# A change to a kernel

A Trainium2 kernel in raw Bass. Each change is traced through the code before it is run; then its result is given, and at the end why.

## The inputs

From the reference program:

~~~python
kernel_name = 'mk_hybrid_d2_jaxref_r8_8602c6'
~~~

The reference program's inputs, by name, type and shape:

~~~text
L0_attn_a_x: float32 [1, 2048, 128]
L0_attn_a_Wq: float32 [128, 512]
L0_attn_a_Wk: float32 [128, 512]
L0_attn_a_Wv: float32 [128, 128]
L0_attn_a_Wg: float32 [128, 128]
L0_attn_a_Wgk1: float32 [128, 16]
L0_attn_a_Wgk2: float32 [16, 512]
L0_attn_a_bgk2: float32 [512]
L0_attn_a_Wo: float32 [128, 128]
L0_attn_a_gnw: float32 [32]
L0_attn_b_Lambda: float32 [64]
L0_attn_b_log_dt: float32 [1]
L0_attn_b_B: float32 [64, 128]
L0_attn_b_C: float32 [128, 64]
L0_attn_b_D: float32 [128]
L0_ffn_w1_w: float32 [512, 128]
L0_ffn_w1_s: float32 [512]
L0_ffn_w2_w: float32 [512, 128]
L0_ffn_w2_s: float32 [512]
L0_ffn_h1_w: float32 [512, 512]
L0_ffn_h1_s: float32 [512]
L0_ffn_h2_w: float32 [512, 512]
L0_ffn_h2_s: float32 [512]
L0_ffn_w3_w: float32 [128, 512]
L0_ffn_w3_s: float32 [128]
L1_attn_a_W_dkv: float32 [128, 32]
L1_attn_a_W_uk: float32 [32, 512]
L1_attn_a_W_uv: float32 [32, 512]
L1_attn_a_W_dq: float32 [128, 64]
L1_attn_a_W_uq: float32 [64, 512]
L1_attn_a_W_qr: float32 [64, 256]
L1_attn_a_W_kr: float32 [128, 32]
L1_attn_a_W_out: float32 [512, 128]
L1_attn_a_idx_wq: float32 [128, 256]
L1_attn_a_idx_wk: float32 [128, 64]
L1_attn_a_idx_w: float32 [4]
L1_attn_a_raw_delta: float32 [16]
L1_attn_b_W_q: float32 [128, 128]
L1_attn_b_b_q: float32 [128]
L1_attn_b_W_k: float32 [128, 128]
L1_attn_b_b_k: float32 [128]
L1_attn_b_W_v: float32 [128, 128]
L1_attn_b_b_v: float32 [128]
L1_attn_b_W_o: float32 [128, 128]
L1_attn_b_b_o: float32 [128]
L1_ffn_w_gate: int32 [384, 128]
L1_ffn_w_up: int32 [384, 128]
L1_ffn_w_down: int32 [128, 384]
~~~

## The kernel

This version passes the check below. Parts that the changes do not touch are left out, as marked.

~~~python
from contextlib import ExitStack
import numpy as np
import concourse.bass as bass
from concourse import mybir
F32 = mybir.dt.float32
F32R = mybir.dt.float32r
I32 = mybir.dt.int32
U32 = mybir.dt.uint32
ALU = mybir.AluOpType
ACT = mybir.ActivationFunctionType
P = 128
T = 2048
C = 512
# ... lines 14 to 16 left out
LN0 = 2
# ... lines 18 to 22 left out
KTOP, LW = 96, 64
# ... lines 24 to 30 left out
WIN = LW + GQ
# ... lines 32 to 39 left out
NM2 = HID2 // P
LH, LDK = 16, 8
INT_SCALE = float(np.float32(1.0 / 127.0))
def shape_tables():
# ... lines 44 to 46 left out
    t["center"] = (np.eye(P) - 1.0 / P).astype(f32)
# ... lines 48 to 59 left out
    half = DR // 2
# ... lines 61 to 77 left out
    first = np.broadcast_to(x < LW, (P, WIN))
    t["score_mask"] = np.where(np.concatenate([own, near], 1), 0, NEG).astype(f32)
    t["score_mask_first"] = np.where(np.concatenate([own, first], 1), 0, NEG).astype(f32)
# ... lines 81 to 89 left out
class Steps:
# ... lines 91 to 97 left out
    def did(self, ins):
        self.k += 1
        ins.then_inc(self.sem, 1)
        self.eng.wait_ge(self.sem, self.base + self.loop + self.k)
def hybrid_kernel(nc, d, out):
    with ExitStack() as ctx:
# ... lines 104 to 112 left out
        xn = sb("xn", [P, T])
# ... lines 114 to 117 left out
        ident, center, mean_col = (load(n) for n in ("ident", "center", "mean_col"))
# ... lines 119 to 146 left out
        def part(*shape, parts=P):
# ... lines 148 to 163 left out
        eG = [part(GH, P) for _ in range(2)]
        qg = [part(GH, P) for _ in range(2)]
        emG, kI, kIT, AT = (part(GH, P) for _ in range(4))
        assert at[0] == ARENA_0
        gWq, gWk, Wm = part(GH * GDK), part(GH * GDK), part(GH, GDK)
        zb = [part(GH, P) for _ in range(2)]
        decay = [part(GH, P) for _ in range(2)]
        cum = [part(GH, P) for _ in range(2)]
        og_sig = part(C)
        vt = [part(P) for _ in range(2)]
        S, S_in = [part(P) for _ in range(2)], part(P)
# ... lines 175 to 178 left out
        gate = part(T)
# ... lines 180 to 192 left out
        o_sq = [part(C) for _ in range(2)]
        o_cols = [part(C // P * GH, GDV) for _ in range(2)]
        at[0] = ARENA_0 + 18 * 512
        o_sd = part(2, C // P * GH)
# ... lines 197 to 240 left out
        i_gated, i_sq, i_sd, i_gate = over("int_gated", [NM2, C]), over("int_sq", [C]), over("int_sd", [C]), over("int_gate", [2, C // 2])
# ... lines 242 to 244 left out
        i_part, lk = over("int_part", [C // 2]), over("lin_keys", [4, P])
        KV_sb, lv = over("lin_keys_x_values", [2 * P]), over("lin_keys_values", [4, 2 * P])
        qf, lq, rd = (place(n, early_offset + 4 * a, shape) for n, a, shape in (
# ... lines 248 to 250 left out
        gate_f, up_f, down_f = (w[:].bitcast(F32) for w in (gate_w, up_w, down_w))
# ... lines 252 to 276 left out
        ln_centered, ln_squared, ln_var, ln_sd, ln_diag, ln_inv, ln_applied = (
            sem("ln_" + n) for n in ("centered", "squared", "var", "sd", "diagonal", "inverse_spread", "applied"))
        dve_step, act_step, pool_step = sem("dve_step"), sem("act_step"), sem("pool_step")
        LOADS = {
            s_tab: ["ident", "center", "mean_col", "ones", "cols", "Wgk1", "Wgk2"],
# ... lines 282 to 298 left out
        (f_w, f_x_hi, f_x, f_up, f_silu, f_gated, f_gated_hi, f_a, f_hid, f_gelu, f_gelu_hi, f_lo, f_down) = (
            sem("ffn_" + n) for n in (
                "weights_rounded", "x_hi", "x_split", "up", "silu", "gated", "gated_hi", "gated_split", "hidden",
                "gelu", "gelu_hi", "gelu_split", "down"))
# ... lines 303 to 312 left out
            sem("index_" + n) for n in ("scores", "relu", "first_head", "head_added", "picked", "permuted", "ready"))
        fixed_rows = sem("fixed_rows")
        gathered = [[sem(f"gathered{b}_{g}") for g in range(NG)] for b in range(2)]
        q_loaded, a_q = sem("queries_loaded"), sem("queries_regrouped")
        v_loaded = [sem(f"local_values_loaded{b}") for b in range(2)]
        (a_gt, a_gts, a_s, a_max, a_exp_s, a_pt, a_pts, a_pv, a_rsum, a_pn, a_otc, a_y, a_x) = (
            sem("attn_" + n) for n in (
                "rows_turned", "rows_rotated", "scores", "max", "probs", "probs_turned",
                "probs_copied", "values", "sum_inverted", "probs_normed", "out_copied", "projected",
                "added"))
        (l_q, l_qr, l_qf, l_W, l_m, l_mc, l_den, l_rd, l_qn, l_y) = (
            sem("lin_" + n) for n in (
                "q", "q_relu", "q_features", "weights_ready", "merged", "merged_copied", "den",
                "den_inverse", "q_normed", "projected"))
        e_up, e_sig, e_a, e_down, e_x, e_kv, e_lk, e_lv, e_KVs, e_KV = (
            sem("tail_" + n) for n in (
                "up", "gate", "gated", "down", "added", "kv", "keys", "values", "keys_x_values",
                "keys_x_values_added"))
        (n_w, n_x_hi, n_x, n_up, n_silu, n_gated, n_gated_hi, n_a, n_down) = (
            sem("int_" + n) for n in ("weights_ready", "x_hi", "x_split", "up", "silu", "gated", "gated_hi",
                                      "gated_split", "down"))
        stored = sem("stored")
        ATTN_LAG = 4
        PICK_SLOTS = NG * NT - 13
# ... lines 337 to 343 stand in the diff
        def pieces_at(s):
            return [(c, s - s0) for c, s0 in PIECE_SLOT.items() if 0 <= s - s0 < NPIECE]
        def piece_ends_at(s):
            return pieces_at(s - 1)
# ... lines 348 to 376 stand in the diff
            return KTOP if i == 0 else i * P + P - LW
        def index_units(i):
            W = index_width(i)
            return [(s0, min(C, W - s0), h) for s0 in range(0, W, C) for h in range(NIH)]
        UNITS_BEFORE = [sum(len(index_units(k)) for k in range(i)) for i in range(NT + 1)]
        N_ROUNDS = JG // 8
        def heads_added(u):
            return u - (u + NIH - 1) // NIH
        SUMS = [[((i, "sum", u), w + 60) for u, (_, w, _) in enumerate(index_units(i))] for i in range(NT)] + [[]]
        PICKS = [[((i, "mask", 0), 190)] +
                 [((i, what, r), index_width(i) + 60) for r in range(N_ROUNDS) for what in ("max", "index", "drop")
                  if (what, r) != ("drop", N_ROUNDS - 1)] +
                 [((i, "turn", 0), 100), ((i, "rows", 0), 100)] for i in range(NT)]
        def cost(todo):
            return sum(c for _, c in todo)
        def spread(todo, first, last):
            run, total = 0, cost(todo)
            for step, c in todo:
                SLOT_STEPS[int(first + (last - first) * run / total) + (step[1] == "rows")].append(step)
                run += c
        SLOT_STEPS = [[] for _ in range(SLOTS)]
        spread(SUMS[FRONT], 0, 1)
        start, per_slot = 1, (cost(sum(SUMS[FRONT + 1:] + PICKS[FRONT:], []))) / (PICK_SLOTS - 1)
# ... lines 400 to 411 left out
        def regroups(s):
            i, at_ = divmod(s - ATTN_LAG, NG)
# ... lines 414 to 425 left out
        LNT, X_LIN = 4 * L_INT0, 4 * L_TOPK + 4
        LNF = LNT + 2 * len(GROUP_TILES)
        NORMS = ((L_GLA, 0), (L_GLA, 1), (L_FFN0, 0), (L_FFN0, 1), (L_SSM, 0), (L_FFN1, 0), (L_SSM, 1), (L_FFN1, 1),
                 (L_TOPK, 0), (L_TOPK, 1))
        SVC_ACT = {0: ("center", 2), 1: ("columns", 2), 2: ("gate", 1), 3: ("center", 3), 4: ("columns", 3),
                   5: ("squares", 0), 6: ("gate", 2), 8: ("center", 4), 9: ("columns", 4), 10: ("squares", 1),
                   11: ("gate", 3), 12: ("squares", 2), 13: ("center", 5), 14: ("columns", 5)}
# ... lines 433 to 442 left out
        def _(sp):
# ... lines 444 to 519 left out
            for s in range(SLOTS):
# ... lines 521 to 532 left out
                i, at_ = divmod(s - ATTN_LAG, NG)
# ... lines 534 to 545 left out
        def _(pool):
            steps = Steps(pool, pool_step)
# ... lines 548 to 550 left out
            def gla():
                def out_gate(c):
                    pool.wait_ge(g_gs, c + 1)
                    pool.tensor_tensor(chunk(gate, c), chunk(gate, c), og_sig, ALU.mult).then_inc(g_gate, 1)
# ... lines 555 to 563 left out
            def x_round(R, which=(0, 1)):
                k, r = HALVES[R]
                for u in which:
                    pool.wait_ge(ln_applied, LN0 + norm_index(k, r) + u + 1)
                    if R > 0:
                        pool.wait_ge(f_up, 8 * R)
                    pool.tensor_copy(x_hi[:, u, :], xn[:, (2 * r + u) * C:(2 * r + u + 1) * C]).then_inc(f_x_hi, 1)
# ... lines 571 to 606 left out
        def _(pe):
            def mm(out_, lhsT, rhs, start=True, stop=True, **kw):
                return pe.matmul(out_, lhsT, rhs, start=start, stop=stop, **kw)
            def norm_center(k, r, which=(0, 1)):
                for u in which:
                    n = norm_index(k, r) + u
                    pe.wait_ge(x_ready, n + 1)
                    pe.wait_ge(ln_applied, LN0 + n - 1)
                    mm(bank[4 + u], center[:], chunk(x, 2 * r + u)).then_inc(ln_centered, 1)
            def norm_var(k, r, which=(0, 1)):
                for u in which:
                    pe.wait_ge(ln_squared, norm_index(k, r) + u + 1)
                    mm(bank[6 + u], ones[:], chunk(xn, 2 * r + u)).then_inc(ln_var, 1)
            def center_chunk(n, o_):
                pe.wait_ge(x_ready, n + 1)
                mm(o_, center[:], chunk(x, n % 4)).then_inc(ln_centered, 1)
# ... lines 623 to 644 left out
            def gla():
                def merge_gates():
                    strip = P // GH
                    for h in range(GH):
                        rows_ = slice(h * strip, (h + 1) * strip)
                        mm(bank[h][:, 0:P], Wgk1[rows_, :], Wgk2[rows_, :], tile_position=(h * strip, 0)).then_inc(t_wm, 1)
                def logits(m, o_):
                    pe.wait_ge(ln_applied, LN0 + m * P // C + 1)
                    for h in range(GH):
                        last = mm(o_[:, h * P:h * P + P], Wm[:, h, :], xn[:, m * P:(m + 1) * P])
                    last.then_inc(g_z, 1)
                def out_gate(c, o_):
                    mm(o_, gWg[:], chunk(xn, c)).then_inc(g_og, 1)
                def keys(n):
                    tokens = xn[:, n * P:(n + 1) * P]
# ... lines 660 to 662 left out
                    mm(bank[2][:, 0:P], tokens, gWv[:]).then_inc(g_v, 1)
                    for h in range(GH):
                        last = mm(bank[1][:, h * P:h * P + P], gWk[:, h * GDK:(h + 1) * GDK], tokens)
                    last.then_inc(g_proj, 1)
                def queries(n):
                    tokens = xn[:, n * P:(n + 1) * P]
# ... lines 669 to 671 left out
                    for h in range(GH):
                        last = mm(bank[0][:, h * P:h * P + P], gWq[:, h * GDK:(h + 1) * GDK], tokens)
                    last.then_inc(g_proj, 1)
                def act_service_read(i):
                    name, c = SVC_ACT.get(i, ("", 0))
                    if name == "center":
# ... lines 678 to 684 left out
                def act_service(i):
                    name, c = SVC_ACT.get(i, ("", 0))
                    if name == "center":
# ... lines 688 to 694 left out
                def dve_service_read(i):
                    name, c = SVC_DVE.get(i, ("", 0))
                    if name == "spread":
                        pe.wait_ge(ln_applied, LN0 + c + 1)
# ... lines 699 to 710 left out
                def tile(i, u):
# ... lines 712 to 730 left out
                    if i == 0:
                        pe.wait_ge(g_ogx, 1)
                        pe.wait_ge(ln_applied, LN0 + 2)
# ... lines 734 to 746 left out
                    for h in range(GH):
                        mm(bank[3][GDV * h:GDV * h + GDV, 0:P], vt[u][:, GDV * h:GDV * h + GDV], AT[:, h, :],
                           stop=False, tile_position=(0, GDV * h), skip_group_check=True)
                    for half in range(2):
# ... lines 751 to 755 left out
                        for h in range(GH):
                            last = mm(bank[3][GDV * h:GDV * h + GDV, lo_:hi_], S[half][:, GDV * h:GDV * h + GDV],
                                      qg[u][:, h, lo_:hi_], start=False, stop=True, tile_position=(0, GDV * h),
                                      skip_group_check=True)
# ... lines 760 to 772 left out
                pe.wait_ge(ln_applied, LN0 + 1)
# ... lines 774 to 778 left out
            def ffn_up(R, j):
                u, m = divmod(j, NM)
# ... lines 781 to 796 left out
            def ffn_half(R):
# ... lines 798 to 855 left out
                if R < 3:
                    k, r = HALVES[R + 1]
                    for u in range(2):
                        ffn_up(R + 1, u)
                        pe.wait_ge(ln_applied, LN0 + norm_index(k, r) + u + 1)
# ... lines 861 to 868 left out
            def ssm_in(r):
                pe.wait_ge(s_ssm, N_SSM)
                for u in range(2):
                    pe.wait_ge(ln_applied, LN0 + norm_index(L_SSM, r) + u + 1)
                    mm(bank[4 + u][0:64, :], sBT[:], chunk(xn, 2 * r + u)).then_inc(ss_u, 1)
# ... lines 874 to 876 left out
            def merge_weights():
                pe.wait_ge(t_w, 64)
                pe.wait_ge(ln_applied, LN0 + norm_index(L_TOPK, 0) + 2)
# ... lines 880 to 898 left out
            def piece(c, k):
                name, o_, tokens = PIECES[k], piece_bank(c, k), xn[:, c * C:(c + 1) * C]
                if c < FRONT:
                    if NPIECE * c + k >= 4:
                        bank_released(*divmod(NPIECE * c + k - 4, NPIECE))
# ... lines 904 to 907 left out
                if name == "ik":
                    pe.wait_ge(ln_applied, LN0 + 4 * L_TOPK + c + 1)
                    last = mm(o_, Wik[:], tokens)
                elif name[:2] == "iq":
                    h = int(name[2])
                    last = mm(o_, Wiq[:, h * P:(h + 1) * P], tokens)
                elif name == "cq":
                    last = mm(o_[0:DCQ, :], Wdq[:], tokens)
                elif name == "raw":
                    last = mm(o_[0:ROW, :], Wkeys[:], tokens)
# ... lines 918 to 931 left out
            def topk_front():
# ... lines 933 to 939 left out
                pe.wait_ge(ln_applied, LN0 + 4 * L_TOPK + 4)
# ... lines 941 to 967 left out
            def index_turn(i):
# ... lines 969 to 973 left out
                for tq in range(4):
                    last = mm(turned_rows[JG * tq:JG * tq + JG, :], idx_f, ident[:, tq:P:4],
                              tile_position=(0, JG * tq), skip_group_check=True)
# ... lines 977 to 1010 left out
            def values(n):
# ... lines 1012 to 1017 left out
                mm(o_, Vloc[b][:, g, :], PTl[n % 2], True, False, skip_group_check=True)
                for j in range(4):
                    last = mm(o_[:, j * w:(j + 1) * w], G[b][:, g * 4 + j, 2 * DR:ROW],
                              PTg[n % 2][:, j * w:(j + 1) * w], False, True, skip_group_check=True)
                last.then_inc(a_pv, 1)
            def out_project(i):
                pe.wait_ge(a_otc, NG * (i + 1))
                for h in range(NH):
                    last = mm(score_bank(NG * i + NG - 1)[:, 3 * P:4 * P], Muv[:, h, :], OT[i % 2][:, h, :], h == 0, h == NH - 1,
                              skip_group_check=True)
# ... lines 1028 to 1053 left out
            def tail_released(g, k):
                (name, n), L = TAIL[g][k], 2 * g + TAIL[g][k][1]
                if name == "center":
                    pe.wait_ge(ln_applied, LN0 + LNT + L + 1)
                elif name == "var":
                    pe.wait_ge(ln_sd, LNT + L + 1)
                elif name == "unit":
                    pe.wait_ge(e_a, UNITS_OF[g] + n + 1)
                elif name == "down":
                    pe.wait_ge(e_x, g + 1)
                elif name == "kv":
                    pe.wait_ge(e_lv, KV_OF[g] + n + 1)
                elif name == "lq":
                    pe.wait_ge(l_qr, n + 1)
                else:
                    pe.wait_ge(e_KV, g + 1)
            def tail_step(g, k):
                (name, n), o_, L = TAIL[g][k], tail_bank(g, k), 2 * g + TAIL[g][k][1]
                tokens = tail_tokens(g, name, n)
                W, before = tokens.stop - tokens.start, TAIL_STEPS.index((g, k)) - 2
                if g == LASTG:
                    if k >= 4:
                        tail_released(g, k - 4)
                elif before >= 0:
                    tail_released(*TAIL_STEPS[before])
                else:
                    bank_released(NCH - 1, NPIECE + before)
                if name == "center":
                    if n == 0:
                        pe.wait_ge(a_x, sum(GROUP_TILES[g]))
                    else:
                        pe.wait_ge(e_x, g + 1)
                    mm(o_[:, 0:W], center[:], x[:, tokens]).then_inc(ln_centered, 1)
                elif name == "var":
# ... lines 1088 to 1108 stand in the diff
                    last.then_inc(e_kv, 1)
                elif name == "lq":
                    pe.wait_ge(ln_applied, LN0 + LNT + 2 * n + 2)
                    mm(o_, lWqT[:], xn[:, tokens]).then_inc(l_q, 1)
                else:
                    if g == LASTG:
                        pe.wait_ge(e_KV, NCH - 1)
                        mm(o_[:, 0:2 * P], ident[:], KV_sb, True, False, skip_group_check=True)
                    pe.wait_ge(e_lk, KV_OF[g] + 2)
                    for j in range(4):
                        for o2, w_, r_ in ((o_[:, 0:P], lv[:, j, P:2 * P], lk[:, j, :]), (o_[:, P:2 * P], lk[:, j, :], ones[:])):
                            last = mm(o2, w_, r_, g != LASTG and j == 0, j == 3, skip_group_check=True)
                    last.then_inc(e_KVs, 1)
            def last_chunk():
                pe.wait_ge(a_x, NT)
# ... lines 1124 to 1131 stand in the diff
                mm(bank[4], lWqT[:], xn[:, (NCH - 1) * C:NCH * C]).then_inc(l_q, 1)
            def last_stages():
                def den(c):
                    pe.wait_ge(l_qf, c + 1)
                    mm(bank[c], KVm[:, 1, :], chunk(qf, c)).then_inc(l_den, 1)
                def merge():
                    pe.wait_ge(l_qr, NCH)
                    mm(bank[4][:, 0:P], KVm[:, 0, :], lWoT[:]).then_inc(l_m, 1)
                def project(c):
                    if c == 0:
                        pe.wait_ge(l_mc, 1)
                    if c >= 2:
                        pe.wait_ge(x_ready, X_LIN + c - 1)
                    pe.wait_ge(l_qn, c + 1)
                    mm(bank[4 + c % 2], merged, chunk(qf, c)).then_inc(l_y, 1)
                def centered(c):
                    pe.wait_ge(x_ready, X_LIN + c + 1)
                    if c >= 2:
                        pe.wait_ge(l_rd, c - 1)
                    mm(bank[(6, 7, 0, 1)[c]], center[:], chunk(x, c)).then_inc(ln_centered, 1)
                def variance(c):
                    pe.wait_ge(ln_squared, LNF + c + 1)
                    if c < 2:
# ... lines 1155 to 1158 left out
                def unit(j):
                    c, m = divmod(j, NM2)
                    if j == 0:
                        pe.wait_ge(x_ready, X_LIN + NCH)
                    elif j == 1:
                        pe.wait_ge(ln_applied, LN0 + LNF + 2)
# ... lines 1165 to 1172 left out
                def down(c):
                    if c < 2:
                        pe.wait_ge(ln_applied, LN0 + LNF + c + 3)
                    else:
                        pe.wait_ge(x_ready, X_LIN + NCH + c - 1)
                    for kk in range(NM2):
                        pe.wait_ge(n_a, NM2 * c + kk + 1)
                        w, at_ = down_w[:, kk * P:kk * P + P], c % 2 * NM2 + kk
                        mm(bank[c % 2], w, a_hi[:, at_, :], kk == 0, False)
                        last = mm(bank[c % 2], w, a_lo[:, at_, :], False, kk == NM2 - 1)
# ... lines 1183 to 1199 left out
                unit(0)
                variance(3)
                for j in range(1, NCH * NM2):
                    unit(j)
                    if j % NM2 == 1 and j > NM2:
                        down(j // NM2 - 1)
                down(NCH - 1)
# ... lines 1207 to 1216 left out
        def _(act):
            steps = Steps(act, act_step)
            fn = nc.scalar.activation
            def center_square(n, o_):
# ... lines 1221 to 1223 left out
                fn(chunk(xn, n % 4), o_, ACT.Copy)
                fn(sq[:, n % 2, :], o_, ACT.Square).then_inc(ln_squared, 1)
            def inverse_columns(n, o_):
# ... lines 1227 to 1229 left out
                steps.did(fn(sd_col[:, n % 2, :], o_[:, 0:C // P], ACT.Ln, bias=eps_col))
                fn(sd_col[:, n % 2, :], sd_col[:, n % 2, :], ACT.Exp, scale=-0.5).then_inc(ln_sd, 1)
            def gla_rms(c, o_):
# ... lines 1233 to 1235 left out
                steps.did(fn(o_sd[:, c % 2, :], o_[:, 0:C // P * GH], ACT.Ln, bias=eps_col))
                fn(o_sd[:, c % 2, :], o_sd[:, c % 2, :], ACT.Exp, scale=-0.5).then_inc(g_rms, 1)
# ... lines 1238 to 1240 left out
            def gla_square(i):
                c, j = divmod(i, C // P)
# ... lines 1243 to 1246 left out
            def gla():
                def gate_log(m):
# ... lines 1249 to 1251 left out
                    steps.did(fn(decay[m % 2], zb[m % 2], ACT.Abs))
                    steps.did(fn(decay[m % 2], decay[m % 2], ACT.Exp, scale=-1.0))
                    fn(decay[m % 2], decay[m % 2], ACT.Ln, bias=one_col).then_inc(g_ln, 1)
                def out_gate(c, o_):
# ... lines 1256 to 1259 left out
                    fn(og_sig, o_, ACT.Exp, scale=-1.0).then_inc(g_ogx, 1)
                    act.wait_ge(g_ogx, c + 1)
                    steps.did(fn(og_sig, og_sig, ACT.Ln, bias=one_col))
                    fn(og_sig, og_sig, ACT.Exp, scale=-1.0).then_inc(g_gs, 1)
                def prepare(n, u):
# ... lines 1265 to 1268 left out
                    fn(eG[u], cum[u], ACT.Exp, scale=1.0 / 16)
                    fn(emG, cum[u], ACT.Exp, scale=-1.0 / 16).then_inc(g_exp, 1)
# ... lines 1271 to 1273 left out
                def service(i):
                    name, c = SVC_ACT.get(i, ("", 0))
                    if name == "center":
# ... lines 1277 to 1310 left out
            def norm_square(k, r, which=(0, 1)):
                for u in which:
                    act.wait_ge(ln_centered, norm_index(k, r) + u + 1)
                    fn(chunk(xn, 2 * r + u), bank[4 + u], ACT.Square).then_inc(ln_squared, 1)
            def norm_spread(k, r, which=(0, 1)):
                if (k, r) != (L_TOPK, 1) and which != (0,):
                    act.preload_act_table_set("natural_log_exp_and_others")
                for u in which:
                    act.wait_ge(ln_var, norm_index(k, r) + u + 1)
                    own = chunk(xn, 2 * r + u)
                    steps.did(fn(own, bank[6 + u], ACT.Ln, scale=1.0 / P, bias=eps_col))
                    fn(own, own, ACT.Exp, scale=-0.5).then_inc(ln_sd, 1)
            def ffn_half(R):
                for j in range(2 * NM):
# ... lines 1325 to 1327 left out
                    fn(f_silu_sb[:, j % 2, :], bank[2 * (j % 2)], ACT.Silu, scale=w1s[:, j % NM:j % NM + 1])\
# ... lines 1329 to 1338 left out
                if R == 0:
                    act.wait_ge(s_ssm, N_SSM)
                    fn(a_exp, lam[:], ACT.Exp)
                    fn(a_dt, log_dt[:], ACT.Exp).then_inc(ss_a, 1)
                    act.wait_ge(ss_a, 2)
                    fn(a_dec, a_neg, ACT.Exp, scale=-1.0).then_inc(ss_a, 1)
                act.preload_act_table_set("gelu_and_others")
                for q in range(4 * NM):
# ... lines 1347 to 1352 left out
                    fn(f_full[:, q % 4, :], bank[m], ACT.Gelu, scale=sc[:, m:m + 1]).then_inc(f_gelu, 1)
# ... lines 1354 to 1374 left out
            def piece(c, k):
                name, o_ = PIECES[k], piece_bank(c, k)
                at_, ring = slice(c * C, (c + 1) * C), slice(c % 2 * C, c % 2 * C + C)
# ... lines 1378 to 1388 left out
                elif name == "raw":
# ... lines 1390 to 1392 left out
                    steps.did(fn(raw[0:2 * DR, :], o_[0:2 * DR, :], ACT.Abs))
                elif name[:2] == "qp":
                    if name == "qp0":
                        act.wait_ge(t_rot, 4 * c)
                    steps.did(fn(mu[:, int(name[2]), :], o_, ACT.Abs))
# ... lines 1398 to 1406 left out
            def piece_exp(c, k):
                if softplus_of(c, k):
                    a = softplus_of(c, k)[0]
                    steps.did(fn(a, a, ACT.Exp, scale=-1.0))
# ... lines 1411 to 1440 left out
            def index_relu(i, k):
# ... lines 1442 to 1447 left out
                if h == 0:
# ... lines 1449 to 1451 left out
                    fn(I_s[:, i % 2, s0:s0 + w], relu[:, 0, 0:w], ACT.Copy, scale=iw[:, 0:1]).then_inc(i_first, 1)
# ... lines 1453 to 1462 left out
            def probs(n):
# ... lines 1464 to 1466 left out
                fn(Pr[n % 2], Sm[n % 2], ACT.Exp, scale=-1.0, bias=least[:, n % 2:n % 2 + 1],
                   accum_out=ssum[:, n % 2:n % 2 + 1]).then_inc(a_exp_s, 1)
            def probs_norm(n):
                b = n % 2
                act.wait_ge(a_exp_s, n + 1)
                steps.did(fn(rsum[:, b:b + 1], ssum[:, b:b + 1], ACT.Ln))
                fn(rsum[:, b:b + 1], rsum[:, b:b + 1], ACT.Exp, scale=-1.0).then_inc(a_rsum, 1)
                act.wait_ge(a_rsum, n + 1)
                fn(Pr[n % 2], Pr[n % 2], ACT.Copy, scale=rsum[:, n % 2:n % 2 + 1]).then_inc(a_pn, 1)
# ... lines 1476 to 1489 left out
            def topk():
# ... lines 1491 to 1516 left out
                        tail_gate(c, k)
                act.wait_ge(t_store_l, STORES_L * NCH)
                steps.leave(steps.k, 1)
            def tail_step(g, k):
                (name, n), o_, L = TAIL[g][k], tail_bank(g, k), 2 * g + TAIL[g][k][1]
                tokens = tail_tokens(g, name, n)
                W = tokens.stop - tokens.start
                if name == "center":
                    act.wait_ge(ln_centered, LNT + L + 1)
                    if L == 0:
                        act.wait_ge(t_rot, 4 * NCH)
                        act.wait_ge(t_store_q, STORES_Q * NCH)
                        act.wait_ge(t_store_g, STORES_Q * NCH)
                    else:
                        act.wait_ge(ln_var, LNT + L)
                    fn(i_sq[:, 0:W], o_[:, 0:W], ACT.Square).then_inc(ln_squared, 1)
                elif name == "var":
                    act.wait_ge(ln_var, LNT + L + 1)
                    if L >= 1:
                        act.wait_ge(ln_applied, LN0 + LNT + L)
                    steps.did(fn(i_sd[:, 0:W], o_[:, 0:W], ACT.Ln, scale=1.0 / P, bias=eps_col))
                    fn(i_sd[:, 0:W], i_sd[:, 0:W], ACT.Exp, scale=-0.5).then_inc(ln_sd, 1)
                elif name == "unit":
                    U = UNITS_OF[g] + n
# ... lines 1541 to 1556 stand in the diff
                if c >= 2:
                    act.wait_ge(l_qf, c - 1)
                fn(lq[:, c % 2, :], o_, ACT.Relu, bias=lbq[:]).then_inc(l_qr, 1)
            def last_chunk():
                for k in range(len(FINAL)):
                    tail_step(LASTG, k)
                    tail_log(LASTG, k)
                    tail_gate(LASTG, k)
                lin_queries(NCH - 1, bank[4])
            def last_stages():
                def den_inverse(c):
                    act.wait_ge(l_den, c + 1)
                    steps.did(fn(rd[:, c, :], bank[c], ACT.Ln, bias=eps_lin_col))
                    fn(rd[:, c, :], rd[:, c, :], ACT.Exp, scale=-1.0).then_inc(l_rd, 1)
                def square(c):
                    act.wait_ge(ln_centered, LNF + c + 1)
                    if c >= 2:
                        act.wait_ge(ln_var, LNF + c - 1)
                    fn(f_sq[:, c % 2, :], bank[(6, 7, 0, 1)[c]], ACT.Square).then_inc(ln_squared, 1)
                def spread_inverse(c):
                    act.wait_ge(ln_var, LNF + c + 1)
                    if c >= 2:
                        act.wait_ge(ln_applied, LN0 + LNF + c - 1)
                    steps.did(fn(f_sd[:, c % 2, :], bank[2 + c % 2], ACT.Ln, scale=1.0 / P, bias=eps_col))
                    fn(f_sd[:, c % 2, :], f_sd[:, c % 2, :], ACT.Exp, scale=-0.5).then_inc(ln_sd, 1)
                def x_round(c):
                    act.wait_ge(ln_applied, LN0 + LNF + c + 1)
                    if c >= 2:
                        act.wait_ge(n_up, NM2 * (c - 1))
                    fn(x_hi[:, c % 2, :], chunk(xn, c), ACT.Copy).then_inc(n_x_hi, 1)
                def gated_round(j):
                    c, m = divmod(j, NM2)
# ... lines 1589 to 1591 left out
                    fn(a_hi[:, c % 2 * NM2 + m, :], f_full[:, j % 4, :], ACT.Copy).then_inc(n_gated_hi, 1)
# ... lines 1593 to 1607 left out
                for j in range(NCH * NM2):
# ... lines 1609 to 1611 left out
                    fn(f_silu_sb[:, j % 2, :], bank[4 + 2 * (j % 2)], ACT.Silu, scale=INT_SCALE).then_inc(n_silu, 1)
                    if j >= 1:
                        gated_round(j - 1)
                    if j in (NM2, 2 * NM2):
                        x_round(j // NM2 + 1)
                gated_round(NCH * NM2 - 1)
# ... lines 1618 to 1621 left out
            steps.leave(steps.k, 1)
# ... lines 1623 to 1627 left out
        def _(dve):
            v = nc.vector
            steps = Steps(dve, dve_step)
            def diagonal(n):
# ... lines 1632 to 1634 left out
                v.tensor_tensor(inv_diag[:, n % 2, :].rearrange("p (j t) -> p j t", t=P),
                                ident[:].unsqueeze(1).to_broadcast([P, C // P, P]),
                                sd_col[:, n % 2, :].unsqueeze(2).to_broadcast([P, C // P, P]), ALU.mult)\
                    .then_inc(ln_diag, 1)
            def apply_inverse(n, o_):
                dve.wait_ge(ln_inv, n + 1)
                v.tensor_tensor(chunk(xn, n % 4), chunk(xn, n % 4), o_, ALU.mult).then_inc(ln_applied, 1)
            def gla_normed(c, o_):
                dve.wait_ge(g_ort, c + 1)
                v.tensor_tensor(chunk(oT, c), chunk(oT, c), o_, ALU.mult).then_inc(g_on, 1)
# ... lines 1645 to 1647 left out
            def gla_read_out(n):
                dve.wait_ge(g_osq, n + 1)
                dve.wait_ge(g_gate, n * P // C + 1)
                tokens = slice(n * P, (n + 1) * P)
                v.scalar_tensor_tensor(oT[:, tokens], bank[3][:, 0:P], gnw[:], gate[:, tokens], ALU.mult, ALU.mult)\
# ... lines 1653 to 1655 left out
            def gla():
# ... lines 1657 to 1660 left out
                def cumulate(m):
                    dve.wait_ge(g_ln, m + 1)
                    steps.did(v.scalar_tensor_tensor(decay[m % 2], zb[m % 2], 0.0, decay[m % 2], ALU.min, ALU.subtract))
                    if m >= 2:
                        dve.wait_ge(g_exp, m - 1)
                    v.tensor_tensor_scan(cum[m % 2].rearrange("p h t -> p (h t)"), scan_keep[:],
                                         decay[m % 2].rearrange("p h t -> p (h t)"), 0.0, ALU.mult, ALU.add).then_inc(g_G, 1)
                def scale_k(n):
                    dve.wait_ge(g_exp, n + 1)
                    dve.wait_ge(g_proj, 2 * n + 1)
                    v.tensor_tensor(kI, heads(bank[1]), emG, ALU.mult).then_inc(g_qk, 1)
                def scale_q(n, u):
                    dve.wait_ge(g_proj, 2 * n + 2)
                    v.scalar_tensor_tensor(qg[u], heads(bank[0]), GDK ** -0.5, eG[u], ALU.mult, ALU.mult)\
# ... lines 1675 to 1683 left out
                def tile(i, u):
# ... lines 1685 to 1687 left out
                    v.tensor_tensor(AT, heads(bank[5]), gla_mask[:].unsqueeze(1).to_broadcast([P, GH, P]),
                                    ALU.mult).then_inc(g_AT, 1)
# ... lines 1690 to 1696 left out
                    for half in range(2):
# ... lines 1698 to 1700 left out
                        steps.did(v.tensor_tensor(S_in, S[half], bank[6 + half][:, 0:P], ALU.add))
# ... lines 1702 to 1704 left out
                        v.tensor_tensor(heads(S[1 - half]), heads(S_in),
                                        eG[u][:, :, end:end + 1].to_broadcast([P, GH, GDV]), ALU.mult)\
# ... lines 1707 to 1735 left out
            def norm_apply(k, r, which=(0, 1)):
                for u in which:
                    dve.wait_ge(ln_sd, norm_index(k, r) + u + 1)
                    own = chunk(xn, 2 * r + u)
                    v.tensor_tensor(own, bank[4 + u], own, ALU.mult).then_inc(ln_applied, 1)
            def x_rest(R, which=(0, 1)):
                for u in which:
                    c = 2 * (R % 2) + u
                    dve.wait_ge(f_x_hi, 2 * R + u + 1)
                    v.tensor_tensor(x_lo[:, u, :], chunk(xn, c), x_hi[:, u, :], ALU.subtract).then_inc(f_x, 1)
# ... lines 1746 to 1751 left out
            def ffn_half(R):
# ... lines 1753 to 1755 left out
                for j in range(2 * NM):
# ... lines 1757 to 1762 left out
                    v.scalar_tensor_tensor(f_full[:, j % 4, :], bank[2 * (j % 2) + 1], w2s[:, m:m + 1],
                                           f_silu_sb[:, j % 2, :], ALU.mult, ALU.mult).then_inc(f_gated, 1)
# ... lines 1765 to 1804 left out
            def add_down(R, u):
                c = 2 * (R % 2) + u
                dve.wait_ge(f_down, 2 * R + u + 1)
                v.scalar_tensor_tensor(chunk(x, c), bank[6 + u], w3s[:], chunk(x, c), ALU.mult, ALU.add).then_inc(x_ready, 1)
            def ssm_decay():
                dve.wait_ge(ss_a, 1)
                v.tensor_tensor(a_neg, a_exp, a_dt, ALU.mult).then_inc(ss_a, 1)
                steps.did(v.memset(keep, 1.0))
                dve.wait_ge(ss_a, 3)
                steps.did(v.tensor_scalar(keep, keep, a_dec, None, ALU.mult))
            def ssm_scan(c):
# ... lines 1816 to 1818 left out
                v.tensor_tensor_scan(chunk(states, c), keep, bank[4 + c % 2][0:64, :],
                                     states[:, c * C - 1:c * C] if c else 0.0, ALU.mult, ALU.add).then_inc(ss_x, 1)
            def ssm_direct(c):
                steps.did(v.scalar_tensor_tensor(chunk(x, c), chunk(xn, c), sD[:], chunk(x, c), ALU.mult, ALU.add))
# ... lines 1823 to 1825 left out
            def piece_end(c, k):
                name, o_ = PIECES[k], piece_bank(c, k)
                at_, ring = slice(c * C, (c + 1) * C), slice(c % 2 * C, c % 2 * C + C)
# ... lines 1829 to 1843 left out
            def keys_rotate(c):
                at_ = slice(c * C, (c + 1) * C)
                dve.wait_ge(t_rawd, c + 1)
                dve.wait_ge(t_krope, 16 * (c + 1))
                v.tensor_tensor(KL[0:2 * DR, at_], raw[0:2 * DR, :], key_rope, ALU.mult).then_inc(t_kl, 1)
            def queries_rotate(c, half):
                which, b = divmod(half, 2)
# ... lines 1851 to 1857 left out
                v.tensor_tensor(rot_tmp[:, 0, :], mu[:, 0, :], f0, ALU.mult)
                steps.did(v.tensor_tensor(rot_tmp[:, 1, :], mu[:, 1, :], f1, ALU.mult))
                v.tensor_tensor(rot[:, half, :], rot_tmp[:, 0, :], rot_tmp[:, 1, :], op).then_inc(t_rot, 1)
                dve.wait_ge(t_rot, 4 * c + half + 1)
            def topk_front():
# ... lines 1863 to 1890 left out
                steps.leave(steps.k, 1)
            def pick(i, what, k):
                W = index_width(i)
                sc = I_s[:, i % 2, 0:W]
                best = top8[:, 8 * (k % N_ROUNDS):8 * (k % N_ROUNDS) + 8]
                if what == "sum":
# ... lines 1897 to 1906 left out
                    v.scalar_tensor_tensor(s_, r_, iw[:, h:h + 1], s_, ALU.mult, ALU.add).then_inc(i_used, 1)
                elif what == "mask":
                    dve.wait_ge(i_used, heads_added(UNITS_BEFORE[i + 1]))
                    if i == 0:
                        steps.did(v.tensor_tensor(sc, sc, index_mask_first[:], ALU.add))
                    else:
                        steps.did(v.tensor_tensor(sc[:, W - P:W], sc[:, W - P:W], index_mask[:], ALU.add))
                elif what == "max":
                    steps.did(v.max(best, sc))
                elif what == "index":
                    steps.did(v.max_index(idx_u[:, 8 * k:8 * k + 8], best, sc))
                elif what == "drop":
                    steps.did(v.match_replace(sc, best, sc, TAKEN))
# ... lines 1920 to 1927 left out
            def rows_rotate(n):
# ... lines 1929 to 1931 left out
                v.tensor_tensor(GT[n % 2].rearrange("r (j p) -> r j p", j=4), bank[2][0:ROW, :].rearrange("r (j p) -> r j p", j=4),
                                rank_rope[:].unsqueeze(1).to_broadcast([ROW, 4, P]), ALU.mult).then_inc(a_gts, 1)
            def row_max(n):
# ... lines 1935 to 1940 left out
                v.tensor_tensor_reduce(out=Sm[b], in0=score_bank(n)[:, 0:KEYS], in1=mask[:], scale=-SCALE,
# ... lines 1942 to 1947 left out
            def topk():
# ... lines 1949 to 1952 left out
                    if 0 <= n - 3 < GROUPS and (n - 3) % NG == NG - 1:
                        add_tile((n - 3) // NG)
                    todo = list(SLOT_STEPS[s])
                    while todo and todo[0][1] != "sum":
                        pick(*todo.pop(0))
                    if 0 <= n < GROUPS:
                        row_max(n)
                    for step in todo:
                        pick(*step)
                    for c, k in piece_ends_at(s):
                        piece_end(c, k)
                        if PIECES[k] == "qp0":
                            keys_rotate(c)
                    for c, half in turns_at(s):
                        queries_rotate(c, half)
                    for c, k in tail_at(s - 1):
                        tail_step(c, k)
                steps.leave(steps.k, 1)
            def tail_step(g, k):
                (name, n), o_, L = TAIL[g][k], tail_bank(g, k), 2 * g + TAIL[g][k][1]
                tokens = tail_tokens(g, name, n)
                W = tokens.stop - tokens.start
                if name == "var":
# ... lines 1976 to 1990 stand in the diff
                    v.scalar_tensor_tensor(x[:, tokens], o_[:, 0:W], INT_SCALE, x[:, tokens], ALU.mult, ALU.add).then_inc(e_x, 1)
                elif name == "kv":
                    K = KV_OF[g] + n
                    dve.wait_ge(e_kv, K + 1)
                    dve.wait_ge(e_KVs, K // 2)
                    both = lv[:, 2 * n:2 * n + 2, :]
                    v.tensor_tensor(both, o_.rearrange("p (j a) -> p j a", j=2), lbkv[:].unsqueeze(1).to_broadcast([P, 2, 2 * P]),
                                    ALU.add).then_inc(e_lv, 1)
                    dve.wait_ge(e_lv, K + 1)
                    for j in range(2):
                        at_ = tokens.start // P + j
                        last = v.tensor_scalar(lk[:, 2 * n + j, :], lv[:, 2 * n + j, 0:P], 0.0, decay_col[:, at_:at_ + 1],
                                               ALU.max, ALU.mult)
                    last.then_inc(e_lk, 1)
                elif name == "KV" and g < LASTG:
                    dve.wait_ge(e_KVs, g + 1)
                    if g == 0:
                        v.tensor_copy(KV_sb, o_[:, 0:2 * P]).then_inc(e_KV, 1)
                    else:
                        dve.wait_ge(e_KV, g)
                        v.tensor_tensor(KV_sb, KV_sb, o_[:, 0:2 * P], ALU.add).then_inc(e_KV, 1)
                elif name == "lq":
                    lin_queries(n)
            def lin_queries(c):
# ... lines 2015 to 2017 left out
                v.tensor_tensor(qf[:, c * C:(c + 1) * C], lq[:, c % 2, :], decay_row[:, c * C:(c + 1) * C],
                                ALU.mult).then_inc(l_qf, 1)
            def last_chunk():
                for k in range(len(FINAL)):
                    tail_step(LASTG, k)
                dve.wait_ge(e_KVs, NCH)
                v.tensor_tensor(KVm, tail_bank(LASTG, len(FINAL) - 1)[:, 0:2 * P].rearrange("p (a e) -> p a e", a=2),
                                same_head[:].unsqueeze(1).to_broadcast([P, 2, P]), ALU.mult).then_inc(l_W, 1)
                lin_queries(NCH - 1)
            def last_stages():
                def q_norm(c):
                    dve.wait_ge(l_rd, c + 1)
                    v.tensor_tensor(chunk(qf, c), chunk(qf, c), rd[:, c, :], ALU.mult).then_inc(l_qn, 1)
# ... lines 2031 to 2034 left out
                def normalize(c):
                    dve.wait_ge(ln_sd, LNF + c + 1)
                    v.tensor_tensor(chunk(xn, c), bank[(6, 7, 0, 1)[c]], f_sd[:, c % 2, :], ALU.mult).then_inc(ln_applied, 1)
                def x_rest(c):
                    dve.wait_ge(n_x_hi, c + 1)
                    v.tensor_tensor(x_lo[:, c % 2, :], chunk(xn, c), x_hi[:, c % 2, :], ALU.subtract).then_inc(n_x, 1)
                def gated_rest(j):
                    c, m = divmod(j, NM2)
                    dve.wait_ge(n_gated_hi, j + 1)
                    at_ = c % 2 * NM2 + m
                    v.tensor_tensor(a_lo[:, at_, :], f_full[:, j % 4, :], a_hi[:, at_, :], ALU.subtract).then_inc(n_a, 1)
                def add_down(c):
                    dve.wait_ge(n_down, c + 1)
                    v.scalar_tensor_tensor(chunk(x, c), bank[c % 2], INT_SCALE, chunk(x, c), ALU.mult, ALU.add)\
# ... lines 2049 to 2063 left out
                for j in range(NCH * NM2):
# ... lines 2065 to 2067 left out
                    v.scalar_tensor_tensor(f_full[:, j % 4, :], bank[5 + 2 * (j % 2)], INT_SCALE, f_silu_sb[:, j % 2, :],
                                           ALU.mult, ALU.mult).then_inc(n_gated, 1)
                    if j >= 1:
                        gated_rest(j - 1)
                    if j in (NM2, 2 * NM2):
                        x_rest(j // NM2 + 1)
                    if j % NM2 == 2 and j > NM2:
                        add_down(j // NM2 - 1)
                gated_rest(NCH * NM2 - 1)
                add_down(NCH - 1)
            v.engine_nop().then_inc(ln_applied, LN0)
# ... lines 2079 to 2083 left out
            steps.leave(steps.k, 1)
# ... lines 2085 to 2112 left out
    half = DR // 2
# ... lines 2114 to 2143 left out
~~~

## The check

Each version is built for the chip and then run in the instruction-level simulator with its race detector on. The run must end, and the outputs must be finite and agree with the reference within bounds. A version can fail by a data race, a semaphore race, a deadlock, NaN or inf, wrong values, a read of memory that it has not written, or a refusal by the build. The simulator fills memory that was never written with NaN and refuses most reads of bytes that still belong to an earlier tile.

## Change 1, to the kernel above

~~~diff
--- before.py
+++ after.py
@@ -337,7 +337,7 @@
         SLOTS = NG * NT + ATTN_LAG + 4
         PIECES = ("ik", "iq0", "iq1", "iq2", "iq3", "cq", "raw", "qp0", "qp1", "rows", "ql0", "ql1")
         NPIECE = len(PIECES)
-        TAIL_SLOT = {0: 52, 1: 75, 2: 103, 3: 122}
+        TAIL_SLOT = {0: 52, 1: 75, 2: 103, 3: 121, 4: 128}
         PIECE_SLOT = {2: 5, 3: 30}
         def piece_bank(c, k):
             return bank[(NPIECE * c + k) % 4] if c < FRONT else bank[(3, 5)[k % 2]]
@@ -348,29 +348,33 @@
         def turns_at(s):
             return [(c, s - s0 - NPIECE) for c, s0 in PIECE_SLOT.items() if 0 <= s - s0 - NPIECE < 4]
         UNITS, HALF = 2 * NM2, C // 2
-        GROUP_TILES = ((0, 4), (4, 4), (8, 4), (12, 2), (14, 2))
+        GROUP_TILES = ((0, 4), (4, 4), (8, 4), (12, 2), (14, 1), (15, 1))
         LASTG = len(GROUP_TILES) - 1
         WHOLE = (("center", 0), ("var", 0), *(("unit", u) for u in range(UNITS)), ("down", 0), ("center", 1), ("var", 1),
                  ("kv", 0), ("kv", 1), ("KV", 0))
-        NEXT = (("center", 0), ("var", 0), ("unit", 0), ("unit", 1), ("unit", 2), ("lq", 0), ("down", 0), ("lq", 1),
-                ("center", 1), ("var", 1), ("lq", 2))
-        FINAL = (("kv", 0), ("center", 0), ("var", 0), ("unit", 0), ("unit", 1), ("unit", 2), ("down", 0), ("center", 1),
-                 ("var", 1), ("kv", 1), ("KV", 0))
-        TAIL = (WHOLE, WHOLE, WHOLE, NEXT, FINAL)
-        TAIL_AT = ((0, 1, 3, 4, 5, 6, 7, 8, 10, 12, 13, 15, 16, 18),) * 3 + ((0, 1, 3, 4, 5, 6, 7, 8, 9, 10, 12),)
+        ONCE = (("center", 0), ("var", 0), *(("unit", u) for u in range(NM2)))
+        NEXT = (*ONCE, ("lq", 0), ("down", 0), ("center", 1), ("var", 1))
+        THEN = (*ONCE, ("lq", 1), ("down", 0), ("lq", 2), ("center", 1), ("var", 1))
+        FINAL = (("kv", 0), *ONCE, ("down", 0), ("center", 1), ("var", 1), ("kv", 1), ("KV", 0))
+        TAIL = (WHOLE, WHOLE, WHOLE, NEXT, THEN, FINAL)
+        TAIL_AT = ((0, 1, 3, 4, 5, 6, 7, 8, 10, 12, 13, 15, 16, 18),) * 3 + ((0, 1, 2, 3, 4, 5, 5, 6, 6), (0, 1, 2, 3, 4, 5, 5, 6, 6, 6))
         TAIL_STEPS = [(g, k) for g, todo in enumerate(TAIL) for k in range(len(todo))]
-        UNITS_OF = (0, UNITS, 2 * UNITS, 3 * UNITS, 3 * UNITS + NM2)
-        KV_OF = (0, 2, 4, None, 6)
+        UNITS_OF = (0, UNITS, 2 * UNITS, 3 * UNITS, 3 * UNITS + NM2, 3 * UNITS + 2 * NM2)
+        KV_OF = (0, 2, 4, None, None, 6)
         def tail_at(s):
             return [(g, k) for g, s0 in TAIL_SLOT.items() for k, at_ in enumerate(TAIL_AT[g]) if s == s0 + at_]
         def tail_bank(g, k):
             return bank[k % 4] if g == LASTG else bank[(3, 5)[TAIL_STEPS.index((g, k)) % 2]]
+        def unit_at(g, n):
+            W = GROUP_TILES[g][1] * P
+            m, part = divmod(n, max(W // HALF, 1))
+            return m, slice(part * HALF, part * HALF + min(W, HALF)), min(W, HALF)
         def tail_tokens(g, name, n):
             t0, nt = GROUP_TILES[g]
             if name == "lq":
                 return slice(n * C, (n + 1) * C)
             if name == "kv":
-                first = (LASTG - 1 if g == LASTG else g)
+                first = (LASTG - 2 if g == LASTG else g)
                 t0, nt = GROUP_TILES[first][0] + 2 * n, 2
             return slice(t0 * P, (t0 + nt) * P)
         def index_width(i):
@@ -1088,21 +1092,21 @@
                     pe.wait_ge(ln_squared, LNT + L + 1)
                     mm(o_[:, 0:W], ones[:], i_sq[:, 0:W]).then_inc(ln_var, 1)
                 elif name == "unit":
-                    m, half = divmod(n, W // HALF)
-                    some = xn[:, tokens.start + half * HALF:tokens.start + (half + 1) * HALF]
+                    m, part_, w = unit_at(g, n)
+                    some = xn[:, tokens.start + part_.start:tokens.start + part_.stop]
                     if n == 0:
                         pe.wait_ge(n_w, 3)
                         pe.wait_ge(ln_applied, LN0 + LNT + 2 * g + 1)
-                    mm(o_[:, 0:HALF], gate_f[:, m * P:m * P + P], some, skip_group_check=True)
-                    mm(o_[:, HALF:C], up_f[:, m * P:m * P + P], some, skip_group_check=True).then_inc(e_up, 1)
+                    mm(o_[:, 0:w], gate_f[:, m * P:m * P + P], some, skip_group_check=True)
+                    mm(o_[:, HALF:HALF + w], up_f[:, m * P:m * P + P], some, skip_group_check=True).then_inc(e_up, 1)
                 elif name == "down":
-                    pe.wait_ge(e_a, UNITS_OF[g] + NM2 * W // HALF)
+                    pe.wait_ge(e_a, UNITS_OF[g] + NM2 * max(W // HALF, 1))
                     for kk in range(NM2):
                         last = mm(o_[:, 0:W], down_f[:, kk * P:kk * P + P], i_gated[:, kk, 0:W], kk == 0, kk == NM2 - 1)
                     last.then_inc(e_down, 1)
                 elif name == "kv":
                     pe.wait_ge(s_lin, N_LIN)
-                    pe.wait_ge(ln_applied, LN0 + LNT + 2 * (g - 1 if (g, n) == (LASTG, 0) else g) + 2)
+                    pe.wait_ge(ln_applied, LN0 + LNT + 2 * (g - 2 if (g, n) == (LASTG, 0) else g) + 2)
                     for j in range(2):
                         last = mm(o_[:, 2 * P * j:2 * P * (j + 1)], xn[:, tokens.start + j * P:tokens.start + (j + 1) * P],
                                   lWkvT[:], skip_group_check=True)
@@ -1124,8 +1128,8 @@
                 pe.wait_ge(a_gts, GROUPS)
                 pe.wait_ge(i_relu, UNITS_BEFORE[NT])
                 pe.wait_ge(i_idx, NT)
-                tail_released(LASTG - 1, len(NEXT) - 2)
-                tail_released(LASTG - 1, len(NEXT) - 1)
+                tail_released(LASTG - 1, len(THEN) - 2)
+                tail_released(LASTG - 1, len(THEN) - 1)
                 for k in range(len(FINAL)):
                     tail_step(LASTG, k)
                 pe.wait_ge(ln_applied, LN0 + LNT + 2 * LASTG + 2)
@@ -1541,16 +1545,17 @@
                     act.wait_ge(e_up, U + 1)
                     if U >= 2:
                         act.wait_ge(e_a, U - 1)
-                    steps.did(fn(i_gate[:, n % 2, :], o_[:, 0:HALF], ACT.Exp, scale=-INT_SCALE))
+                    w = unit_at(g, n)[2]
+                    steps.did(fn(i_gate[:, n % 2, 0:w], o_[:, 0:w], ACT.Exp, scale=-INT_SCALE))
                 elif name == "lq":
                     lin_queries(n, o_)
             def tail_log(g, k):
                 if TAIL[g][k][0] == "unit":
-                    e = i_gate[:, TAIL[g][k][1] % 2, :]
+                    e = i_gate[:, TAIL[g][k][1] % 2, 0:unit_at(g, TAIL[g][k][1])[2]]
                     steps.did(fn(e, e, ACT.Ln, bias=one_col))
             def tail_gate(g, k):
                 if TAIL[g][k][0] == "unit":
-                    e = i_gate[:, TAIL[g][k][1] % 2, :]
+                    e = i_gate[:, TAIL[g][k][1] % 2, 0:unit_at(g, TAIL[g][k][1])[2]]
                     fn(e, e, ACT.Exp, scale=-1.0).then_inc(e_sig, 1)
             def lin_queries(c, o_):
                 act.wait_ge(l_q, c + 1)
@@ -1976,15 +1981,15 @@
                     dve.wait_ge(ln_sd, LNT + L + 1)
                     v.tensor_tensor(xn[:, tokens], tail_bank(g, k - 1)[:, 0:W], i_sd[:, 0:W], ALU.mult).then_inc(ln_applied, 1)
                 elif name == "unit":
-                    m, half = divmod(n, W // HALF)
+                    m, part_, w = unit_at(g, n)
                     dve.wait_ge(e_sig, UNITS_OF[g] + n + 1)
                     if n == 0:
                         dve.wait_ge(e_down, g)
                     if n >= 1:
                         dve.wait_ge(e_a, UNITS_OF[g] + n)
-                    e = i_gate[:, n % 2, :]
-                    steps.did(v.scalar_tensor_tensor(i_part, o_[:, 0:HALF], INT_SCALE, e, ALU.mult, ALU.mult))
-                    v.scalar_tensor_tensor(i_gated[:, m, half * HALF:(half + 1) * HALF], o_[:, HALF:C], INT_SCALE, i_part,
+                    e = i_gate[:, n % 2, 0:w]
+                    steps.did(v.scalar_tensor_tensor(i_part[:, 0:w], o_[:, 0:w], INT_SCALE, e, ALU.mult, ALU.mult))
+                    v.scalar_tensor_tensor(i_gated[:, m, part_], o_[:, HALF:HALF + w], INT_SCALE, i_part[:, 0:w],
                                            ALU.mult, ALU.mult).then_inc(e_a, 1)
                 elif name == "down":
                     dve.wait_ge(e_down, g + 1)
~~~

### Trace

1. The diff in order.
 - `TAIL_SLOT`: group 3 starts at 121 (was 122), and a group 4 starts at 128.
 - `GROUP_TILES`: tiles 14 and 15 become two one-tile groups. `LASTG` goes 4 to 5; `NEXT`, `THEN`, `FINAL`, `TAIL`, `TAIL_AT`, `UNITS_OF`, `KV_OF` follow.
 - `unit_at` gives row block, slice and width; `tail_tokens` takes `LASTG - 2`.
 - PE: the unit and down shapes on banks 3/5 (0 to 3 in the last group), the kv wait on `ln_applied`, and the `THEN` releases in `last_chunk`.
 - ACT: `i_gate` narrowed to `0:w`.
 - DVE: `i_part`, `i_gated` and the bank slices narrowed.

2. Table lengths. The old `NEXT` has units 0 to 2 and the old down waited for `NM2*256//256` of them, so NM2 = 3. `ONCE` has 5 entries, `NEXT` 9, `THEN` 10, `FINAL` 11. The new `TAIL_AT` rows have 9 and 10 entries, so no step is dropped. Group 3 occupies slots 121 to 127, group 4 128 to 134. The old maximum, 122+12 = 134, was served by DVE at `tail_at(s - 1)` in slot 135, so slot 134 is still inside the loop.

3. Does `part` inside `unit_at` destroy the allocator of that name? The assignment is local to `unit_at`, so it does not. For W=512, n=5 gives m=2, slice 256:512, w=256. For W=256, n=2 gives m=2, 0:256. For W=128, `max(0,1)` gives m=n, 0:128, w=128. The old `W // HALF` would have divided by zero there; every printed use is replaced.

4. Semaphore totals. `UNITS_OF` is 0, 6, 12, 18, 21, 24 and matches the unit counts 6,6,6,3,3,3. Down in group 4 waits e_a 21+3 = 24; in group 0 it waits 0+3*2 = 6. `LNF = LNT + 2 * len(GROUP_TILES)` becomes LNT+12, and six groups make 12 centers, vars and applies. `e_x` and `e_down` count one per group, so `g + 1` holds through g=5. `a_x` is awaited at 14, 15 and 16 for groups 3, 4 and 5: tiles 13, 14 and 15 added.

5. Keys and values. For group 5, kv 0 covers tiles 12 and 13 and kv 1 tiles 14 and 15, since `GROUP_TILES[3][0]` is 12. kv 0 waits `LNT + 2*3 + 2` = LNT+8, which is the second norm of group 3 (L=7). kv 1 waits LNT+12, past tile 14 (LNT+10) and tile 15. `KV_OF[5]=6` gives K=6, 7; DVE waits `e_KVs` 3, which groups 0 to 2 reach, and PE waits `e_KV` 3. The None entries belong to groups with no kv step. All close.

6. Query steps: lq0 waits LNT+2, lq1 LNT+4, lq2 LNT+6, ready after groups 0, 1 and 2. The order 0, 1, 2, then 3 in `last_chunk`, keeps the cumulative l_q, l_qr, l_qf counts in step. ACT's lq2 waits l_qf 1, so lq buffer 0 is free.

7. PSUM banks. `TAIL_STEPS` index is 42 to 50 for group 3 and 51 to 60 for group 4, alternating banks 3 and 5. Each step releases the one two earlier: group 4 center0 (51) releases index 49, center1 of group 3. The last two, 59 (bank 5) and 60 (bank 3), are `THEN` entries 8 and 9, which `last_chunk` releases. DVE's var reads `tail_bank(g, k-1)`, and center sits directly before var in every list. Can the next step overwrite that center early? It waits `ln_applied ... L + 1`, raised by that very DVE read. Bank reuse is guarded, so no PSUM collision arises here.

8. Narrow units in PSUM: gate fills columns 0:128, up fills 256:384. Both are single start matmuls. The Trainium skill's PSUM page says `first_mm` clears bits and not data, and nothing accumulates onto the gate half later. ACT reads 0:128; DVE reads 0:128 and 256:384. All were written, and down reads `i_gated[:, kk, 0:128]`, exactly the columns written.

9. Is `i_gate` reused too early across groups? Units 20 and 21 both have n%2 = 0, while ACT at U=21 waits only e_a 20. But ACT also waits e_up 22; PE's unit 0 of group 4 follows down of group 3 in PE order, and that waited e_a 21. So unit 20's read precedes it. The same chain covers U=24 after U=23: PE down waited e_a 24. `i_part` and `i_gated` are held by `dve.wait_ge(e_down, g)` at n=0 and e_a afterwards.

10. `i_sq` and `i_sd`: ACT center waits ln_var LNT+L and ACT var waits ln_applied LN0+LNT+L, both per L, so splitting the group keeps the hand-over. A var's PE matmul waits ln_squared for its own L.

11. The tighter slots: can they deadlock? Old gaps for a DVE result were two slots (var at 1, unit at 3; down at 10, center at 12). Now var at 1 is followed by unit0 at 2, unit2 at 4 by down at 5, and down at 5 by center1 at 6. DVE runs the step of slot s-1 at the end of its slot s, so PE's unit0 in slot 123 waits on the end of DVE's slot 123, after `row_max(n)`, which needs PE's scores.

12. Testing that. If PE issues its attention work of the slot before the tail, DVE reaches its tail and no cycle exists. If the scores that DVE needs came after the tail in the PE slot, PE and DVE would wait on each other. PE's slot loop (within lines 1028 to 1053) is left out, so its order is not shown. Printed DVE order puts the tail last in the slot, and ACT's printed fragment also ends its loop body with `tail_gate`; neither establishes PE's order.

13. Several steps in one slot: slot 134 has lq2, center1, var1. PE lq2 releases lq1 (ACT, slot before); center1 waits e_x for down of slot 133, done by DVE in slot 134; var1 waits l_qr 3 and ln_squared from ACT. ACT takes lq2, center1, var1 in that order, and none waits on a later PE step. DVE's earlier items, lq1 then down, need only PE and ACT work of slot 133. Within the tail no cycle appears.

14. The timing of a_x. `add_tile` runs where n-3 = 8i+7, taking NG to be 8. With n lagging s by `ATTN_LAG`, an assignment in an unprinted line, tile 13 is added at slot 118 and tile 14 at 126, before centers at 121 and 128. Tile 15 lands at 134, before `last_chunk`.

15. Earlier first use of `lq` and `qf` (slot 126 instead of 128): those are placed over early buffers, and the placement lines are left out. Nothing printed shows a live tenant there.

16. Weighing. Every count, width, bank and token range closes. The riskiest new access is PE's unit0 waiting on DVE's apply from the same slot; the DVE side closes by `for c, k in tail_at(s - 1)`, whose inputs were issued one slot earlier, while PE's own slot order stays unseen. The printed lines show no fault. A pass is forecast, with deadlock as the residual risk.

Verdict before the run: it passes the check (chance of passing: 74 in 100).

### Result

The version passed the check. It also gave the right result on a Trainium2 chip.

## Why change 1 passed

A near version deadlocked:

~~~text
DeadlockException: Deadlock detected!
simulate(): machine quiescent with 5 timeline(s) still parked — deadlock:
  Core 0: DVE waits for PE, PE waits for DVE.
  The program has branches, so an instruction said to be still to come may never run.
  Core 0: DVE is stuck at I-15513 (EventSemaphore, just before kernel.py:2002): tail_kv (Sem241) is 6 and must be >= 7. PE I-8381 (Matmult, kernel.py:613) would add 1, but comes 3 instructions after I-8378, where PE is stuck; 1 more instruction would add to it.
[cut]
~~~

From that version to this one:

~~~diff
--- before.py
+++ after.py
@@ -338,5 +338,5 @@
         PIECES = ("ik", "iq0", "iq1", "iq2", "iq3", "cq", "raw", "qp0", "qp1", "rows", "ql0", "ql1")
         NPIECE = len(PIECES)
-        TAIL_SLOT = {0: 52, 1: 75, 2: 103, 3: 122, 4: 129}
+        TAIL_SLOT = {0: 52, 1: 75, 2: 103, 3: 121, 4: 128}
         PIECE_SLOT = {2: 5, 3: 30}
         def piece_bank(c, k):
~~~

The tightest margin is the end of the slot loop. DVE runs a tail step one slot late, through `for c, k in tail_at(s - 1)`, so a step in the last slot of `range(SLOTS)` is never run by DVE. `SLOTS = NG * NT + ATTN_LAG + 4` is 136 if NG is 8 (its line is left out), so the last usable slot is 134. `TAIL_SLOT` with `4: 128` puts the last `THEN` offsets, 6, 6, 6, at exactly 134, as the old 122 + 12 did.

The near version's `4: 129` puts "lq" 2, "center" 1 and "var" 1 at 135. DVE then leaves `topk` without the second apply of group 4 and enters `last_chunk`, whose first entry is ("kv", 0). With K = 6 it waits `e_kv` for 7, as the message says: `tail_kv` is 6 and must be at least 7. PE is stuck 3 instructions before the matmul that adds it. Likely its wait is `tail_released(LASTG - 1, len(THEN) - 2)`, that is `ln_applied` at LN0 + LNT + 10, which the skipped step would have raised; the message does not name it. The rule comes from the code; the message agrees.

The trace in hindsight. Step 2 decided it: "Group 4 128 to 134", served by DVE in slot 135. Step 2 takes slot 135 to be inside the loop from the earlier kernel, which passed with a tail step at slot 134; the slots of step 14 rest on NG = 8, whose line is left out, and the near version's hang fits that value. Step 16 ranked the same-slot apply as riskiest, while the one-slot margin of step 2 was what the near version broke. The pass settles the doubt of step 12 about PE's order within a slot for these offsets, and that of step 15 about the earlier use of `lq` and `qf`, in the simulator; the chip gave the right result too.

To carry over. When work is rescheduled in a slot table whose consumer runs `tail_at(s - 1)`, check that each last start plus offset is at most two below the slot count, or the consumer silently skips steps that others wait for.
